# A change to a kernel

A Trainium2 kernel in Tile for eight cores. Each change is traced through the code before it is run; then its result is given, and at the end why.

## The inputs

From the reference program:

~~~python
kernel_name = 'mk_sandwich_d2_jaxref_r8_1e046e'
~~~

The reference program's inputs, by name, type and shape, before any split over the cores:

~~~text
L0_attn_x: bfloat16 [2, 512, 256]
L0_attn_wq: bfloat16 [256, 256]
L0_attn_wk: bfloat16 [64, 256]
L0_attn_wv: bfloat16 [64, 256]
L0_attn_wo: bfloat16 [256, 256]
L0_ffn_W1: bfloat16 [1024, 256]
L0_ffn_W2: bfloat16 [256, 1024]
L0_ffn_W3: bfloat16 [1024, 256]
L1_attn_Wk: bfloat16 [256, 256]
L1_attn_bk: bfloat16 [256]
L1_attn_Wv: bfloat16 [256, 256]
L1_attn_bv: bfloat16 [256]
L1_attn_Wr: bfloat16 [256, 256]
L1_attn_br: bfloat16 [256]
L1_attn_Wo: bfloat16 [256, 256]
L1_attn_bo: bfloat16 [256]
L1_attn_tmk: bfloat16 [256]
L1_attn_tmv: bfloat16 [256]
L1_attn_tmr: bfloat16 [256]
L1_attn_u: bfloat16 [256]
L1_attn_w: bfloat16 [256]
L1_ffn_gate_w: bfloat16 [256, 32]
L1_ffn_wg: bfloat16 [32, 256, 96]
L1_ffn_wu: bfloat16 [32, 256, 96]
L1_ffn_wd: bfloat16 [32, 96, 256]
L1_ffn_sg: bfloat16 [256, 704]
L1_ffn_su: bfloat16 [256, 704]
L1_ffn_sd: bfloat16 [704, 256]
L1_ffn_seg: bfloat16 [256, 1]
~~~

## The kernel

This version passes the check below.

~~~python
import ml_dtypes
import numpy as np
from contextlib import ExitStack
import concourse.bass as bass
import concourse.tile as tile
from concourse import mybir
from concourse.masks import make_identity
F32 = mybir.dt.float32
BF = mybir.dt.bfloat16
I32 = mybir.dt.int32
F16 = mybir.dt.float16
ENG = mybir.EngineType
NF = 3776
ACT = mybir.ActivationFunctionType
ALU = mybir.AluOpType
AX = mybir.AxisListType
GROUPS = [list(range(8))]
EPS = 1e-5
def input_shard_spec():
    all8 = (("core_a", "core_b", "hbm"), None)
    spec = {n: all8 for n in ("L0_ffn_W1", "L0_ffn_W3", "L0_ffn_W2", "L1_attn_Wk", "L1_attn_Wv", "L1_attn_Wr", "L1_attn_Wo")}
    spec["L0_attn_x"] = ("core_a", None, None)
    return spec
def _hadamard(n):
    h = np.ones((1, 1), np.float32)
    while h.shape[0] < n:
        h = np.block([[h, h], [h, -h]])
    return h
def kernel(tc: tile.TileContext, ins: dict, outs: list) -> None:
    nc = tc.nc
    v, a, g, t, sy = nc.vector, nc.scalar, nc.gpsimd, nc.tensor, nc.sync
    out = outs[0]
    es = ExitStack()
    with es:
        es.enter_context(tc.manual_schedule(engines={ENG.PE, ENG.Activation, ENG.DVE, ENG.SP, ENG.Pool}))
        sb = es.enter_context(tc.sbuf_pool(name="sb", bufs=1))
        wk2 = es.enter_context(tc.sbuf_pool(name="wk2", bufs=2))
        ps = es.enter_context(tc.psum_pool(name="ps", bufs=1))
        def S(shape, dt=BF, name=None):
            return sb.tile(shape, dt, name=name)
        def PG(shape, dt=F32):
            return ps.tile(shape, dt, name="pg", tag="g", bufs=4)
        def PS2(shape, dt=F32):
            return ps.tile(shape, dt, name="ps2", tag="s", bufs=2)
        x_sb = S([128, 4, 256], BF, "x_sb")
        xv = ins["L0_attn_x"][0, :, :].rearrange("(n p) d -> p n d", p=128)
        wkv_n = S([128, 256], BF, "wkv_n")
        def load_nat(name, nm, ob, eng=sy):
            tl = S([128, ob, ins[name].shape[1]], BF, nm)
            eng.dma_start(tl[:], ins[name][:, :].rearrange("(o p) i -> p o i", p=128))
            return tl
        sy.dma_start(x_sb[:, 0:2, :], xv[:, 0:2, :])
        sy.dma_start(x_sb[:, 2:4, :], xv[:, 2:4, :])
        wq_n = load_nat("L0_attn_wq", "wq_n", 2)
        sy.dma_start(wkv_n[0:64, :], ins["L0_attn_wk"][:, :])
        sy.dma_start(wkv_n[64:128, :], ins["L0_attn_wv"][:, :])
        w13_n = S([128, 2, 256], BF, "w13_n")
        sy.dma_start(w13_n[:, 0, :], ins["L0_ffn_W1"][:, :])
        sy.dma_start(w13_n[:, 1, :], ins["L0_ffn_W3"][:, :])
        w2_n = S([32, 1024], BF, "w2_n")
        sy.dma_start(w2_n[:], ins["L0_ffn_W2"][:, :])
        wt_n = S([32, 4, 256], BF, "wt_n")
        for i, nm in enumerate(("Wk", "Wv", "Wr", "Wo")):
            sy.dma_start(wt_n[:, i, :], ins["L1_attn_" + nm][:, :])
        had_d = nc.inline_tensor((_hadamard(128) / 32.0).astype(ml_dtypes.bfloat16))
        had = S([128, 128], BF, "had")
        sy.dma_start(had[:], had_d[:, :])
        cols = {}
        def load_col(nm, eng=sy):
            c = S([128, 2], BF, "c_" + nm)
            eng.dma_start(c[:], ins["L1_attn_" + nm][:].rearrange("(k p) -> p k", p=128))
            cols[nm] = c
        for nm in ("tmk", "tmv"):
            load_col(nm)
        wo_n = load_nat("L0_attn_wo", "wo_n", 2)
        bo_r = S([1, 256], BF, "bo_r")
        bz_r = S([3, 256], BF, "bz_r")
        bv_r = S([1, 256], BF, "bv_r")
        gw = S([128, 2, 33], BF, "gw")
        wgs = S([128, 32, 2, 96], BF, "wgs")
        wus = S([128, 32, 2, 96], BF, "wus")
        sgs = S([128, 2, 704], BF, "sgs")
        sus = S([128, 2, 704], BF, "sus")
        wds = S([128, 30, 256], BF, "wds")
        def load_exp(dst, nm):
            srcw = ins[nm][:, :, :].rearrange("e (p k) f -> p e (k f)", k=2)
            for q in range(4):
                sy.dma_start(dst[:, 8 * q:8 * q + 8, :, :].rearrange("p e k f -> p e (k f)"), srcw[:, 8 * q:8 * q + 8, :])
        xr0 = S([128, 256], BF, "xr0")
        js = sy.partition_id() % 4
        for m in range(4):
            sy.dma_start(xr0[32 * m:32 * m + 32, :], ins["L0_attn_x"][0, bass.ds(js * 32 + 128 * m, 32), :])
        load_exp(wgs, "L1_ffn_wg")
        def small_loads():
            for nm in ("tmr", "w", "br"):
                load_col(nm, g)
            g.dma_start(bo_r[:], ins["L1_attn_bo"][:].unsqueeze(0))
            for i, nm in enumerate(("u", "bk", "w")):
                g.dma_start(bz_r[i:i + 1, :], ins["L1_attn_" + nm][:].unsqueeze(0))
            g.dma_start(sgn[:], sgn_d[:, :])
            g.dma_start(bv_r[:], ins["L1_attn_bv"][:].unsqueeze(0))
            g.dma_start(gw[:, :, 0:32], ins["L1_ffn_gate_w"][:, :].rearrange("(p k) e -> p k e", k=2))
            g.dma_start(gw[:, :, 32:33], ins["L1_ffn_seg"][:, :].rearrange("(p k) e -> p k e", k=2))
        def late_loads():
            sy.dma_start(sgs[:], ins["L1_ffn_sg"][:, :].rearrange("(p k) f -> p k f", k=2))
            sy.dma_start(sus[:], ins["L1_ffn_su"][:, :].rearrange("(p k) f -> p k f", k=2))
            load_exp(wus, "L1_ffn_wu")
        def last_loads():
            sdv, wdv = ins["L1_ffn_sd"], ins["L1_ffn_wd"][:, :, :].rearrange("e f d -> (e f) d")
            sy.dma_start(wds[:, 0:5, :], sdv[0:640, :].rearrange("(n p) d -> p n d", p=128))
            sy.dma_start(wds[0:64, 5, :], sdv[640:704, :])
            sy.dma_start(wds[64:128, 5, :], wdv[0:64, :])
            for n0, n1 in ((0, 8), (8, 16), (16, 23)):
                sy.dma_start(wds[:, 6 + n0:6 + n1, :],
                             wdv[64 + 128 * n0:64 + 128 * n1, :].rearrange("(n p) d -> p n d", p=128))
            sy.dma_start(wds[0:64, 29, :], wdv[3008:3072, :])
        a.preload_act_table_set("natural_log_exp_and_others")
        ident = S([128, 128], BF, "ident")
        make_identity(nc, ident[:])
        tri = S([128, 128], BF, "tri")
        g.memset(tri[:], 3e38)
        g.affine_select(out=tri[:], in_=tri[:], compare_op=ALU.is_ge, fill=0.0, base=0,
                        pattern=[[1, 128]], channel_multiplier=-1)
        hz = S([128, 32], F32, "hz")
        g.memset(hz[:], 1.0)
        g.memset(hz[:, 0:8:4], 0.0)
        wqT = S([128, 2, 8, 128], BF, "wqT")
        g.memset(wqT[:, :, 4:8, :], 0.0)
        Pb = [[S([128, 8, 128], BF, f"Pa{i}"), S([128, 8, 128], BF, f"Pb{i}"), S([128, 8, 96], BF, f"Pc{i}")] for i in range(2)]
        wkT = S([128, 2, 2, 128], BF, "wkT")
        V9 = S([128, 4, 8, 9], F16, "V9")
        onesf = S([128, 128], F32, "onesf")
        ones1 = S([1, 128], BF, "ones1")
        sgn_d = nc.inline_tensor(np.repeat(np.array([[1.0], [1.0], [-1.0]], np.float32), 128, axis=1).astype(ml_dtypes.bfloat16))
        sgn = S([3, 128], BF, "sgn")
        epst = S([128, 1], F32, "epst")
        sums = S([128, 4], F32, "sums")
        hr = S([128, 72], F16, "hr")
        C = S([128, 2, 40], F32, "C")
        zer = S([128, 512], BF, "zer")
        v.memset(zer[:], 0.0)
        v.memset(epst[:], EPS)
        hl = S([128, 2], F32, "hl")
        v.memset(hl[:], 0.0)
        v.memset(hl[0:64, 0:1], 1.0)
        v.memset(hl[64:128, 1:2], 1.0)
        v.memset(hr[:, 0:8], 0.0)
        v.memset(C[:], 0.0)
        v.memset(wkT[:], 0.0)
        v.memset(wqT[:, :, 0:4, :], 0.0)
        v.memset(onesf[:], 1.0)
        v.memset(ones1[:], 1.0)
        v.memset(V9[:], 1.0)
        pid = v.partition_id()
        j = pid % 4
        b4 = (pid // 4) * 4
        isel = S([128, 160], F16, "isel")
        v.tensor_copy(isel[:, 0:128], ident[:])
        v.tensor_copy(isel[:, 128:160], ident[:, bass.ds(j * 32, 32)])
        id16 = isel[:, 0:128]
        ajunk = S([128, 512], BF, "ajunk")
        for P in Pb:
            g.memset(P[1][:, :, 0:32], 0.0)
        def warm(n, cols_=512):
            pw = PG([128, 512], F32)
            for _ in range(n):
                t.matmul(pw[:, 0:cols_], lhsT=zer[:, 0:128], rhs=zer[:, 0:cols_], start=True, stop=True)
        def small(nm):
            return wk2.tile([128, 1], F32, name=nm)
        def rsq(var, eps, tag):
            l = small(tag + "l")
            r = small(tag + "r")
            a.activation(l[:], var, ACT.Ln, bias=eps)
            a.activation(r[:], l[:], ACT.Exp, scale=-0.5)
            return r
        def stats(src, tag):
            st = wk2.tile([128, 6], F32, name=tag + "st")
            mv = wk2.tile([128, 2], F32, name=tag + "mv")
            v.bn_stats(st[:], src)
            v.bn_aggr(mv[:], st[:])
            return mv
        def ln_pair(py, xc, vx, eps, tag, mid=None):
            mv = stats(py, tag)
            r = rsq(mv[:, 1:2], eps, tag + "a")
            yc = wk2.tile([128, 256], F32, name="yc")
            v.tensor_scalar(yc[:], py, mv[:, 0:1], None, ALU.subtract)
            junk = wk2.tile([128, 256], F32, name="junk")
            c2 = small(tag + "c2")
            v.scalar_tensor_tensor(junk[:], yc[:], 2.0 / 256, xc, ALU.mult, ALU.mult, accum_out=c2[:])
            t1 = small(tag + "t1")
            v2 = S([128, 1], F32, tag + "v2")
            v.scalar_tensor_tensor(t1[:], mv[:, 1:2], r[:], c2[:], ALU.mult, ALU.add)
            v.scalar_tensor_tensor(v2[:], t1[:], r[:], vx, ALU.mult, ALU.add)
            r2 = rsq(v2[:], epst[:], tag + "b")
            xcn = S([128, 256], F32, tag + "xc")
            v.scalar_tensor_tensor(xcn[:], yc[:], r[:], xc, ALU.mult, ALU.add)
            xh = S([128, 256], F16, tag + "xh")
            v.tensor_scalar(xh[:], xcn[:], r2[:], None, ALU.mult)
            return xh, xcn, v2
        def to_feature_major(src, dst, step=False, eng=None):
            p = PG([128, 2, 128], F16)
            for k in range(2):
                in_ = src[:, k:256:2] if step else src[:, k * 128:(k + 1) * 128]
                t.transpose(p[:, k, :], in_, id16)
            if eng is v:
                v.tensor_copy(dst, p[:])
            else:
                a.copy(dst, p[:])
        mv4 = S([128, 4, 2], F32, "mv4")
        xh = S([128, 4, 256], F16, "xh")
        xT = S([128, 2, 4, 160], F16, "xT")
        wvT = S([128, 2, 64], BF, "wvT")
        Ksb = S([128, 2, 512], BF, "Ksb")
        Qsb = S([128, 2, 4, 128], BF, "Qsb")
        pt = {}
        ptile = []
        def ap_kb(kb):
            v.tensor_scalar(xh[:, kb, :], x_sb[:, kb, :], mv4[:, kb, 0:1], rs4[:, kb:kb + 1], ALU.subtract, ALU.mult)
        def tr_kb(kb):
            if kb < 2:
                ptile.append(PS2([128, 2, 512], F32))
            p = ptile[kb % 2][:, kb // 2, 0:320].rearrange("p (k f) -> p k f", k=2)
            for k in range(2):
                t.matmul(p[:, k, :], lhsT=xh[:, kb, k * 128:(k + 1) * 128], rhs=isel[:], start=True, stop=True)
            pt[kb] = p
        def ev(kb, eng):
            (v.tensor_copy if eng is v else a.copy)(xT[:, :, kb, :], pt[kb])
        def k_proj(s, b0, b1, eng):
            p = PG([128, 512], F32)
            n = 128 * (b1 - b0)
            for k in range(2):
                t.matmul(p[:, 0:n].rearrange("p (b c) -> p b c", c=128), lhsT=wkT[:, k, s, :], rhs=xT[:, k, b0:b1, 0:128],
                         start=(k == 0), stop=(k == 1))
            dst = Ksb[:, s, 128 * b0:128 * b1]
            if eng is v:
                v.tensor_scalar(dst, p[:, 0:n], kb1[:], None, ALU.add)
            else:
                a.activation(dst, p[:, 0:n], ACT.Identity, bias=kb1[:])
        def q_proj(s, eng):
            p = PG([128, 4, 128], F32)
            for gg in range(4):
                for k in range(2):
                    t.matmul(p[:, gg, :].rearrange("p (m r) -> p m r", r=32), lhsT=wqT[:, k, 4 * s + gg, :],
                             rhs=xT[:, k, :, 128:160], start=(k == 0), stop=(k == 1))
            (v.tensor_copy if eng is v else a.copy)(Qsb[:, s, :, :], p[:])
        kb1 = S([128, 1], F32, "kb1")
        v.tensor_reduce(kb1[:], ident[:, 8:128:32], axis=AX.X, op=ALU.add)
        mask = S([128, 32], BF, "mask")
        v.tensor_copy(mask[:], tri[:, bass.ds(j * 32, 32)])
        pwq = {}
        def wq_tr(s):
            p = PG([128, 2, 128], BF)
            for k in range(2):
                t.transpose(p[:, k, :], wq_n[:, s, k * 128:(k + 1) * 128], ident[:])
            pwq[s] = p
        def wq_sign(s):
            for k in range(2):
                a.activation(wqT[:, k, 4 * s:4 * s + 4, :].rearrange("p g (r w) -> p r g w", w=32)[:, :, :, 0:8],
                             pwq[s][:, k, :].rearrange("p (r g d) -> p r g d", g=4, d=8), ACT.Sign)
        def bn(kb):
            st = wk2.tile([128, 6], F32, name="st4", bufs=4)
            v.bn_stats(st[:], x_sb[:, kb, :])
            return st
        lr = S([128, 4], F32, "lr")
        rs4 = S([128, 4], F32, "rs4")
        def rsq2(k0):
            a.activation(lr[:, k0:k0 + 2], mv4[:, k0:k0 + 2, 1], ACT.Ln, bias=epst[:])
            a.activation(rs4[:, k0:k0 + 2], lr[:, k0:k0 + 2], ACT.Exp, scale=-0.5)
        warm(7)
        a.activation(ajunk[:], wq_n[:].rearrange("p o i -> p (o i)"), ACT.Abs, accum_out=sums[:, 0:1])
        for k0 in (0, 2):
            sts = [bn(k0), bn(k0 + 1)]
            for i in range(2):
                v.bn_aggr(mv4[:, k0 + i, :], sts[i][:])
        rsq2(0)
        rsq2(2)
        wq_tr(0)
        pkv = PG([128, 2, 128], BF)
        for k in range(2):
            t.transpose(pkv[:, k, :], wkv_n[:, k * 128:(k + 1) * 128], ident[:])
        wq_tr(1)
        for kb in range(4):
            ap_kb(kb)
            tr_kb(kb)
        a.activation(wkT[:].rearrange("p k s (r w) -> p k (s r) w", w=32)[:, :, :, 0:8],
                     pkv[:, :, 0:64].rearrange("p k (h d) -> p k h d", d=8), ACT.Sign)
        wq_sign(0)
        ev(0, a)
        ev(2, a)
        a.activation(ajunk[:, 0:256], wkv_n[:], ACT.Abs, accum_out=sums[:, 3:4])
        ev(1, v)
        ev(3, v)
        k_proj(0, 0, 1, v)
        wq_sign(1)
        v.tensor_scalar(sums[:, 1:3], hl[:], sums[:, 3:4], None, ALU.mult)
        q_proj(0, a)
        psm = PG([128, 4], F32)
        t.matmul(psm[:, 0:3], lhsT=onesf[:], rhs=sums[:, 0:3], start=True, stop=True)
        scl = S([128, 4], F32, "scl")
        v.tensor_scalar(scl[:, 1:3], psm[:, 1:3], 1.0 / 16384, EPS, ALU.mult, ALU.max)
        v.tensor_scalar(scl[:, 0:1], psm[:, 0:1], 1.0 / 65536, EPS, ALU.mult, ALU.max)
        esc = S([128, 1], F32, "esc")
        v.scalar_tensor_tensor(esc[:], scl[:, 0:1], float(1.0 / np.sqrt(8.0)), scl[:, 1:2], ALU.mult, ALU.mult)
        fi = S([1, 1], I32, "fi")
        v.tensor_scalar(fi[:], esc[0:1, :], float(60.0 / 524288), None, ALU.is_gt)
        k_proj(0, 1, 4, v)
        a.activation(wvT[:], pkv[:, :, 64:128], ACT.Sign)
        flag = nc.values_load(fi[0:1, 0:1], engines=[ENG.PE, ENG.DVE], min_val=0, max_val=1)
        def v_proj():
            p = PG([128, 4, 64], F32)
            for kb in range(4):
                for k in range(2):
                    t.matmul(p[:, kb, :], lhsT=xT[:, k, kb, 0:128], rhs=wvT[:, k, :], start=(k == 0), stop=(k == 1))
            v.tensor_copy(V9[:, :, :, 0:8], p[:].rearrange("p n (h d) -> p n h d", d=8))
        Mk = S([128, 512], F32, "Mk")
        mx = S([128, 2, 4, 4], F32, "mx")
        Lm = S([128, 128], BF, "Lm")
        def row_max(s):
            chain = tc.alloc_semaphore(f"chain{s}")
            n_ = [0]
            def seq(eng, ins_fn):
                eng.wait_ge(chain, n_[0])
                ins_fn().then_inc(chain, 1)
                n_[0] += 1
            pslow = PG([128, 512], F32)
            with tc.If(flag > 0):
                done = {}
                with tc.tile_critical(name=f"rowmax{s}", done=done):
                    for kb in range(4 if s == 0 else 0):
                        seq(v, lambda: v.memset(Lm[:], 0.0))
                        if kb:
                            seq(v, lambda: v.memset(Lm[:, 0:32 * kb], -1e30))
                        seq(v, lambda: v.tensor_scalar(Lm[:, 32 * kb:32 * kb + 32], mask[:], 0.5, -1e30, ALU.is_lt, ALU.mult))
                        seq(t, lambda: t.matmul(pslow[:, 0:128], lhsT=Lm[:], rhs=ident[:], start=True, stop=True))
                        seq(v, lambda: v.tensor_copy(Mk[:, kb * 128:(kb + 1) * 128], pslow[:, 0:128]))
                    for r in range(4):
                        for gg in range(4):
                            seq(t, lambda: t.matmul(pslow[:], lhsT=Qsb[32 * r:32 * r + 9, s, gg, :],
                                                    rhs=Ksb[32 * r:32 * r + 9, s, :], start=True, stop=True,
                                                    tile_position=(32 * r, 0)))
                            seq(v, lambda: v.tensor_tensor(pslow[:], pslow[:], Mk[:], ALU.add))
                            seq(v, lambda: v.tensor_reduce(mx[:, s, r, gg:gg + 1], pslow[:], axis=AX.X, op=ALU.max))
                    for gg in range(4):
                        seq(v, lambda: v.memset(Lm[:], 0.0))
                        seq(v, lambda: v.tensor_scalar(Lm[:, 8:128:32], mx[:, s, :, gg], -1.0, None, ALU.mult))
                        seq(t, lambda: t.matmul(pslow[:, 0:128], lhsT=Lm[:], rhs=ident[:], start=True, stop=True))
                        seq(v, lambda: v.tensor_tensor(Qsb[:, s, gg, :], Qsb[:, s, gg, :], pslow[:, 0:128], ALU.add))
                    done[(chain, n_[0])] = [Qsb, Ksb, mx, Mk, Lm, pslow, ident] + ([mask] if s == 0 else [])
        row_max(0)
        fill = []
        xc0 = S([128, 256], F32, "xc0")
        mv0 = S([128, 2], F32, "mv0")
        epsa = S([128, 1], F32, "epsa")
        def f_res2():
            st = wk2.tile([128, 6], F32, name="st0")
            v.bn_stats(st[:], xr0[:])
            v.bn_aggr(mv0[:], st[:])
            v.tensor_scalar(xc0[:], xr0[:], mv0[:, 0:1], None, ALU.subtract)
        def f_voA():
            v.tensor_reduce(sums[:, 3:4], wo_n[:].rearrange("p o i -> p (o i)"), axis=AX.X, op=ALU.add,
                            apply_absolute_value=True)
        def f_vo():
            p = PG([128, 1], F32)
            t.matmul(p[:], lhsT=onesf[:], rhs=sums[:, 3:4], start=True, stop=True)
            v.tensor_scalar(scl[:, 3:4], p[:], 1.0 / 65536, EPS, ALU.mult, ALU.max)
            vo = small("vo")
            v.tensor_tensor(vo[:], scl[:, 2:3], scl[:, 3:4], ALU.mult)
            v.tensor_tensor(vo[:], vo[:], vo[:], ALU.mult)
            v.reciprocal(vo[:], vo[:])
            v.tensor_scalar(epsa[:], vo[:], EPS, None, ALU.mult)
        snd = S([128, 1152], BF, "snd")
        rcv = S([128, 8, 1152], BF, "rcv")
        s13 = snd[:, 0:512].rearrange("p (w k f) -> p w k f", w=2, k=2)
        s2 = snd[:, 512:768].bitcast(F16)
        s4 = snd[:, 768:1152].rearrange("p (i k f) -> p i k f", i=6, k=2)
        w2f = [S([128, 8, 32], F32 if i < 3 else F16, f"w2f{i}") for i in range(4)]
        tms = S([128, 4, 2], F32, "tms")
        for i, nm in enumerate(("tmk", "tmv")):
            g.tensor_copy(tms[:, 2 * i, :], cols[nm][:])
            g.tensor_scalar(tms[:, 2 * i + 1, :], cols[nm][:], -1.0, 1.0, ALU.mult, ALU.add)
        def f_w2():
            p = PG([128, 8, 32], BF)
            for hi in range(8):
                t.transpose(p[:, hi, :], w2_n[:, hi * 128:(hi + 1) * 128], ident[0:32, 0:32])
            v.tensor_copy(w2f[0][:], p[:])
            for i, d in enumerate((4, 2, 1)):
                cv = w2f[i][:].rearrange("p (x two d) f -> p x two d f", two=2, d=d)
                nv = w2f[i + 1][:].rearrange("p (x two d) f -> p x two d f", two=2, d=d)
                if d == 4:
                    A_, B_, C_, D_ = cv[:, 0, 0], cv[:, 0, 1], nv[:, 0, 0], nv[:, 0, 1]
                else:
                    A_, B_, C_, D_ = cv[:, :, 0], cv[:, :, 1], nv[:, :, 0], nv[:, :, 1]
                g.tensor_tensor(C_, A_, B_, ALU.add)
                g.tensor_tensor(D_, A_, B_, ALU.subtract)
        def f_w2h():
            p = PG([128, 256], F32)
            t.matmul(p[:], lhsT=had[:], rhs=w2f[3][:].rearrange("p a b -> p (a b)"), start=True, stop=True)
            v.tensor_copy(s2, p[:])
        def f_w13():
            p = PG([128, 2, 2, 128], BF)
            for w in range(2):
                for k in range(2):
                    t.transpose(p[:, w, k, :], w13_n[:, w, k * 128:(k + 1) * 128], ident[:])
            v.tensor_copy(s13, p[:])
        def f_wt():
            p = PG([128, 4, 2, 32], BF)
            for w in range(4):
                for k in range(2):
                    t.transpose(p[:, w, k, :], wt_n[:, w, k * 128:(k + 1) * 128], ident[0:32, 0:32])
            for w in range(2):
                v.tensor_tensor(s4[:, 2 * w:2 * w + 2], p[:, w].unsqueeze(1).to_broadcast([128, 2, 2, 32]),
                                tms[:, 2 * w:2 * w + 2, :].unsqueeze(3).to_broadcast([128, 2, 2, 32]), ALU.mult)
            v.tensor_copy(s4[:, 4:6], p[:, 2:4])
        n2w = S([128, 2], F32, "n2w")
        n64w = S([128, 2], F32, "n64w")
        brf = S([128, 2], F32, "brf")
        tmr = S([128, 2], F32, "tmr")
        def consts():
            g.tensor_scalar(n2w[:], cols["w"][:], -2.0, None, ALU.mult)
            g.tensor_scalar(n64w[:], cols["w"][:], -64.0, None, ALU.mult)
            g.tensor_copy(brf[:], cols["br"][:])
            g.tensor_copy(tmr[:], cols["tmr"][:])
        def f_send():
            with tc.collective(replica_groups=GROUPS, shared_outs=[rcv[:]], sems=1) as cc:
                (rs,) = cc.sems
                inc = cc.remote_dma_broadcast_einops(rcv[:], snd[:], remote_sem=rs, repeat="R p f -> S p R f")
                cc.wait_inc(rs, inc, acquire=[rcv[:]])
            sy.dma_start(gate[:], rcv[0:1, 7, 1150:1152])
            late_loads()
            small_loads()
            consts()
        gate = S([1, 2], BF, "gate")
        def W13(w, k, hb):
            return rcv[:, hb, (2 * w + k) * 128:(2 * w + k + 1) * 128]
        def W2P(hi):
            return rcv[:, :, 512 + 32 * hi:512 + 32 * hi + 32].bitcast(F16)
        wts = S([128, 10, 256], BF, "wts")
        def f_wts():
            g.tensor_copy(wts[:].rearrange("p i (r f) -> p r i f", r=8),
                          rcv[:, :, 768:1088].rearrange("p r (i f) -> p r i f", f=32))
        def WTl(i, k, h):
            return wts[:, 2 * i + k, h * 128:(h + 1) * 128]
        def WTr(i, k):
            o = 768 + (2 * i + k) * 32
            return rcv[:, :, o:o + 32]
        po = {}
        groups = [(s, rp) for s in range(2) for rp in range(2)]
        items = [(gi, it) for gi in range(4) for it in ((0, 1, 2), (0, 2, 1))[gi % 2]]
        sc_t = {}
        parts = [[(0, 0, 128)], [(1, 32, 96)], [(2, 64, 64), (3, 96, 32)]]
        def scores(n):
            gi, it = items[n]
            s, rp = groups[gi]
            pss = PS2([128, 2, 512], F32)
            o = 0
            w = sum(x_[2] for x_ in parts[it])
            for kb, q0, nq in parts[it]:
                for r2 in range(2):
                    r = 2 * rp + r2
                    t.matmul(pss[:, r2, 0:4 * w].rearrange("p (g q) -> p g q", g=4)[:, :, o:o + nq],
                             lhsT=Ksb[32 * r:32 * r + 9, s, kb * 128:(kb + 1) * 128],
                             rhs=Qsb[32 * r:32 * r + 9, s, :, q0:128],
                             start=True, stop=True, tile_position=(32 * r, 0))
                o += nq
            sc_t[n] = pss
        def softexp(n):
            gi, it = items[n]
            w = (128, 96, 96)[it]
            P = Pb[gi % 2][it]
            o = (0, 32, 0)[it]
            a.activation(P[:, :, o:o + w].rearrange("p (r g) q -> p r g q", r=2),
                         sc_t[n][:, :, 0:4 * w].rearrange("p r (g q) -> p r g q", g=4), ACT.Exp, scale=esc[:])
            if it < 2:
                d = P[:, :, o:o + 32]
                v.tensor_tensor(d, d, mask[:].unsqueeze(1).to_broadcast([128, 8, 32]), ALU.min)
            else:
                for c in (0, 64):
                    d = P[:, :, c:c + 32]
                    v.tensor_tensor(d, d, mask[:].unsqueeze(1).to_broadcast([128, 8, 32]), ALU.min)
        def av(n):
            gi, it = items[n]
            s, rp = groups[gi]
            if n % 6 == 0:
                po[s] = ps.tile([128, 4, 4, 9], F32, name="po", tag="g", bufs=4)
            P = Pb[gi % 2][it]
            for h in range(8):
                r, gg = 2 * rp + h // 4, h % 4
                if it < 2:
                    t.matmul(po[s][:, r, gg, :], lhsT=P[:, h, :], rhs=V9[:, it, 4 * s + r, :], start=(n % 6 == 0 and h == 0),
                             stop=(n % 6 == 5 and h == 7))
                else:
                    t.matmul(po[s][64:128, r, gg, :], lhsT=P[:, h, 0:64], rhs=V9[:, 2, 4 * s + r, :], start=False, stop=False,
                             tile_position=(0, 64))
                    t.matmul(po[s][96:128, r, gg, :], lhsT=P[:, h, 64:96], rhs=V9[:, 3, 4 * s + r, :], start=False, stop=False,
                             tile_position=(0, 96))
        at = S([128, 2, 16, 8], F16, "at")
        atT = S([128, 2, 128], F16, "atT")
        pat = {}
        def norm(s):
            rec = wk2.tile([128, 16], F32, name="rec")
            pv_ = po[s][:].rearrange("p r g e -> p (r g) e")
            v.reciprocal(rec[:], pv_[:, :, 8])
            v.tensor_tensor(at[:, s], pv_[:, :, 0:8], rec[:].unsqueeze(2).to_broadcast([128, 16, 8]), ALU.mult)
        def norm_t(s):
            p = PG([128, 128], F16)
            t.transpose(p[:], at[:, s].rearrange("p h d -> p (h d)"), id16)
            v.tensor_copy(atT[:, s, :], p[:])
        woT = S([128, 2, 256], BF, "woT")
        pwo = {}
        def f_wo():
            pwo[0] = PG([128, 2, 256], BF)
            for k in range(2):
                for s in range(2):
                    t.transpose(pwo[0][:, k, s * 128:(s + 1) * 128], wo_n[:, s, k * 128:(k + 1) * 128], ident[:])
        fillers = {0: [v_proj, lambda: q_proj(1, v)], 1: [lambda: k_proj(1, 0, 4, v)], 2: [f_w2, f_w13],
                   3: [f_wt, lambda: row_max(1)], 4: [f_voA],
                   5: [f_w2h, f_send, f_wts], 6: [f_res2], 7: [lambda: norm(0), f_vo], 8: [lambda: norm_t(0)], 10: [f_wo]}
        scores(0)
        scores(1)
        for n in range(12):
            softexp(n)
            if n + 2 < 12:
                scores(n + 2)
            if n > 0:
                av(n - 1)
            for f in fillers.get(n, []):
                f()
        a.activation(woT[:], pwo[0][:], ACT.Sign)
        av(11)
        warm(2)
        norm(1)
        norm_t(1)
        warm(1)
        py = PG([128, 256], F32)
        for k in range(2):
            t.matmul(py[:], lhsT=atT[:, k, :], rhs=woT[:, k, :], start=(k == 0), stop=(k == 1))
        warm(6)
        xh1, xc1, v1_ = ln_pair(py[:], xc0[:], mv0[:, 1:2], epsa[:], "n1")
        a.preload_act_table(ACT.Silu)
        xT1 = S([128, 2, 128], F16, "xT1")
        to_feature_major(xh1[:], xT1[:], eng=v)
        hT = S([128, 8, 128], BF, "hT")
        for half in range(2):
            p = PS2([128, 2, 4, 128], F32)
            for q in range(2):
                for wi in range(2):
                    for hb in (2 * q, 2 * q + 1):
                        for k in range(2):
                            t.matmul(p[:, wi, hb, :], lhsT=W13(wi, k, 4 * half + hb), rhs=xT1[:, k, :], start=(k == 0), stop=(k == 1))
            for q in range(2):
                sl = wk2.tile([128, 2, 128], F32, name="sl", bufs=4)
                a.activation(sl[:], p[:, 0, 2 * q:2 * q + 2], ACT.Silu)
                h0 = 4 * half + 2 * q
                v.tensor_tensor(hT[:, h0:h0 + 2, :], sl[:], p[:, 1, 2 * q:2 * q + 2], ALU.mult)
        a.preload_act_table_set("natural_log_exp_and_others")
        py = PG([128, 256], F32)
        for hb in range(8):
            t.matmul(py[:], lhsT=hT[:, hb, :], rhs=W2P(hb), start=(hb == 0), stop=(hb == 7))
        hmask = S([128, 8], F32, "hmask")
        v.tensor_copy(hmask[:], hz[:, bass.ds(j * 8, 8)])
        xh2, xc2, v2_ = ln_pair(py[:], xc1[:], v1_[:], epst[:], "n2")
        XP = S([128, 2, 4, 33], F16, "XP")
        p = PG([128, 2, 128], F16)
        for k in range(2):
            t.transpose(p[:, k, :], xh2[:, k * 128:(k + 1) * 128], id16)
        hs = S([128, 2, 4], F16, "hs")
        v.tensor_copy(hs[:], p[:].rearrange("p k (m r) -> p k m r", r=32)[:, :, :, 31])
        v.tensor_copy(XP[:, :, :, 1:33], p[:].rearrange("p k (m r) -> p k m r", r=32))
        with tc.collective(replica_groups=GROUPS, shared_outs=[hr[:, 8:72]], sems=1) as cc:
            (rs,) = cc.sems
            inc = cc.remote_dma_broadcast_einops(hr[:, 8:72].rearrange("p (s f) -> p s f", s=8),
                                                 hs[:].rearrange("p k m -> p (k m)"), remote_sem=rs,
                                                 repeat="R p f -> S p R f")
            cc.wait_inc(rs, inc, acquire=[hr[:, 8:72]])
        slot = b4 + (j + 3) % 4
        hbase = slot * 8 + (j + 3) // 4 + 7
        hx = S([128, 2, 4], F16, "hx")
        v.tensor_tensor(hx[:], hr[:, bass.ds(hbase, 8)].rearrange("p (k m) -> p k m", k=2),
                        hmask[:].rearrange("p (k m) -> p k m", k=2), ALU.mult)
        v.tensor_copy(XP[:, :, :, 0], hx[:])
        pk = PG([128, 2, 128], F32)
        pv = PG([128, 2, 128], F32)
        for (pp, wp) in ((pk, 0), (pv, 2)):
            for h in range(2):
                o_ = pp[:, h, :].rearrange("p (m r) -> p m r", r=32)
                br_, rh = (bz_r, sgn[:]) if wp == 0 else (bv_r, ones1[:])
                t.matmul(pp[:, h, :], lhsT=br_[:, h * 128:(h + 1) * 128], rhs=rh, start=(h == 0), stop=False)
                for k in range(2):
                    t.matmul(o_, lhsT=WTl(wp, k, h), rhs=XP[:, k, :, 1:33], start=False, stop=False)
                for k in range(2):
                    t.matmul(o_[:, :, 1:32], lhsT=WTl(wp + 1, k, h), rhs=XP[:, k, :, 1:32], start=False, stop=False)
            for h in range(2):
                o_ = pp[:, h, :].rearrange("p (m r) -> p m r", r=32)
                for k in range(2):
                    t.matmul(o_[:, :, 0], lhsT=WTl(wp + 1, k, h), rhs=hx[:, k, :], start=False, stop=(k == 1 and h == 1))
        dm = S([128, 2, 128], F32, "dm")
        ym = S([128, 2, 128], F32, "ym")
        D = S([128, 2, 2, 128], F32, "D")
        E1 = S([128, 2, 128], F32, "E1")
        ysum = S([128, 8], F32, "ysum")
        cs = S([128, 3, 8], F32, "cs")
        e1m = S([128, 8], F32, "e1m")
        E1v = E1[:].rearrange("p h (m r) -> p (h m) r", r=32)
        E1f = E1[:].rearrange("p h c -> p (h c)")
        v.tensor_scalar(dm[:], pk[:], 0.0, None, ALU.min)
        v.tensor_scalar(ym[:], pk[:], 0.0, None, ALU.max)
        a.activation(D[:, 1], dm[:], ACT.Exp)
        for h in range(2):
            a.activation(E1[:, h, :], ym[:, h, :], ACT.Exp, scale=-1.0, bias=n2w[:, h:h + 1])
        v.tensor_reduce(ysum[:], ym[:].rearrange("p h (m r) -> p (h m) r", r=32), axis=AX.X, op=ALU.add)
        v.tensor_tensor(D[:, 0], pv[:], D[:, 1], ALU.mult)
        v.tensor_tensor(e1m[:], E1v[:, :, 0], hmask[:], ALU.mult)
        v.memset(E1v[:, :, 0], 0.0)
        dx = S([128, 2, 4, 32], F32, "dx")
        rin = S([128, 2, 4, 32], BF, "rin")
        g.tensor_tensor(dx[:], XP[:, :, :, 1:33], XP[:, :, :, 0:32], ALU.subtract)
        for k in range(2):
            g.tensor_scalar(dx[:, k], dx[:, k], tmr[:, k:k + 1], None, ALU.mult)
        g.tensor_tensor(rin[:], dx[:], XP[:, :, :, 0:32], ALU.add)
        for h in range(2):
            a.activation(cs[:, 2, 4 * h:4 * h + 4], ysum[:, 4 * h:4 * h + 4], ACT.Exp, scale=-1.0, bias=n64w[:, h:h + 1])
        A = S([128, 2, 256], F32, "A")
        for q in range(2):
            v.tensor_tensor_scan(A[:, q, :], E1f, D[:, q].rearrange("p h c -> p (h c)"), 0.0, ALU.mult, ALU.add)
        v.tensor_copy(cs[:, 0:2, :], A[:].rearrange("p q (n r) -> p q n r", r=32)[:, :, :, 31])
        cr = S([128, 8, 24], F32, "cr")
        with tc.collective(replica_groups=GROUPS, shared_outs=[cr[:]], sems=1) as cc:
            (rs,) = cc.sems
            inc = cc.remote_dma_broadcast_einops(cr[:], cs[:].rearrange("p q n -> p (q n)"), remote_sem=rs,
                                                 repeat="R p f -> S p R f")
            rf = rin[:].rearrange("p k m r -> p k (m r)")
            sg = S([128, 2, 128], F32, "sg")
            sgb = S([128, 2, 128], BF, "sgb")
            a.activation(sg[:], rf, ACT.Exp, scale=-1.0)
            a.activation(sg[:], sg[:], ACT.Ln, bias=onesf[:, 0:1])
            a.activation(sgb[:], sg[:], ACT.Exp, scale=-1.0)
            rsl = S([128, 2, 128], BF, "rsl")
            g.tensor_tensor(rsl[:], sgb[:], rf, ALU.mult)
            pr = PG([128, 2, 128], F32)
            for h in range(2):
                for k in range(2):
                    t.matmul(pr[:, h, :], lhsT=WTl(4, k, h), rhs=rsl[:, k, :], start=(k == 0), stop=(k == 1))
            rr = S([128, 2, 128], F32, "rr")
            for h in range(2):
                a.activation(rr[:, h, :], pr[:, h, :], ACT.Identity, bias=brf[:, h:h + 1])
            cc.wait_inc(rs, inc, acquire=[cr[:]])
        warm(6)
        gate2 = S([1, 2], F32, "gate2")
        sy.dma_start(gate2[:], cr[0:1, 7, 22:24])
        last_loads()
        ct = S([128, 3, 8, 4], F32, "ct")
        v.tensor_copy(ct[:], cr[:, bass.ds(b4, 4), :].rearrange("p j (q n) -> p q n j", q=3))
        v.memset(ct[:, 2, 0:8:4, 0:1], 0.0)
        for q in range(2):
            v.tensor_tensor_scan(C[:, q, 1:33], ct[:, 2].rearrange("p n j -> p (n j)"),
                                 ct[:, q].rearrange("p n j -> p (n j)"), 0.0, ALU.mult, ALU.add)
        inj = S([128, 2, 8], F32, "inj")
        v.tensor_tensor(inj[:], C[:, :, bass.ds(j, 32)].rearrange("p q (n f) -> p q n f", f=4)[:, :, :, 0],
                        e1m[:].unsqueeze(1).to_broadcast([128, 2, 8]), ALU.mult)
        Dv = D[:].rearrange("p q h (m r) -> p q (h m) r", r=32)[:, :, :, 0]
        v.tensor_tensor(Dv, Dv, inj[:], ALU.add)
        A2 = S([128, 2, 256], F32, "A2")
        rb = S([128, 256], F32, "rb")
        ar = S([128, 256], F32, "ar")
        wr = S([128, 2, 128], BF, "wr")
        v.tensor_tensor_scan(A2[:, 1, :], E1f, D[:, 1].rearrange("p h c -> p (h c)"), 0.0, ALU.mult, ALU.add)
        a.activation(rb[:], A2[:, 1, :], ACT.Ln)
        a.activation(rb[:], rb[:], ACT.Exp, scale=-1.0)
        v.tensor_tensor_scan(A2[:, 0, :], E1f, D[:, 0].rearrange("p h c -> p (h c)"), 0.0, ALU.mult, ALU.add)
        v.tensor_tensor(ar[:], A2[:, 0, :], rr[:].rearrange("p h c -> p (h c)"), ALU.mult)
        v.tensor_tensor(wr[:].rearrange("p h c -> p (h c)"), ar[:], rb[:], ALU.mult)
        py = PG([128, 256], F32)
        t.matmul(py[:], lhsT=ones1[:], rhs=bo_r[:], start=True, stop=False)
        for h in range(2):
            t.matmul(py[:], lhsT=wr[:, h, :], rhs=WTr(5, h), start=False, stop=(h == 1))
        warm(7)
        xh3, xc3, v3_ = ln_pair(py[:], xc2[:], v2_[:], epst[:], "n3")
        a.preload_act_table(ACT.Silu)
        xT3 = S([128, 2, 128], F16, "xT3")
        to_feature_major(xh3[:], xT3[:], step=True, eng=v)
        x3 = S([128, 256], F32, "x3")
        g.tensor_scalar(x3[:], xc3[:], mv0[:, 0:1], None, ALU.add)
        pg_ = PG([128, 33], F32)
        for k in range(2):
            t.matmul(pg_[:], lhsT=xT3[:, k, :], rhs=gw[:, k, :], start=(k == 0), stop=(k == 1))
        chunks = [("s", 0, 352), ("s", 352, 352)] + [("e", e, 96 * min(5, 32 - e)) for e in range(0, 32, 5)]
        offs = [0]
        for c_ in chunks:
            offs.append(offs[-1] + c_[2])
        pgus = {}
        def gate_up(ci):
            kind, o, w = chunks[ci]
            if ci == 2:
                pgu = (PG([128, 512], F32), PG([128, 512], F32))
            else:
                pt_ = PS2([128, 2, 512], F32)
                pgu = (pt_[:, 0], pt_[:, 1])
            for wi, (we, ws) in enumerate(((wgs, sgs), (wus, sus))):
                for k in range(2):
                    rhs = ws[:, k, o:o + w] if kind == "s" else we[:, o:o + w // 96, k, :]
                    t.matmul(pgu[wi][:, 0:w], lhsT=xT3[:, k, :], rhs=rhs, start=(k == 0), stop=(k == 1))
            pgus[ci] = pgu
        h_all = S([128, NF], BF, "h_all")
        s1s = {}
        def silu(ci):
            w = chunks[ci][2]
            s1 = wk2.tile([128, 480], F32, name="s1", bufs=3)
            a.activation(s1[:, 0:w], pgus[ci][0][:, 0:w], ACT.Silu)
            s1s[ci] = s1
        def muls(ci):
            kind, o, w = chunks[ci]
            pu, s1 = pgus[ci][1], s1s[ci]
            if kind == "s":
                v.scalar_tensor_tensor(h_all[:, offs[ci]:offs[ci] + w], pu[:, 0:w], sig[:], s1[:, 0:w], ALU.mult, ALU.mult)
            else:
                for i in range(w // 96):
                    v.scalar_tensor_tensor(h_all[:, offs[ci] + 96 * i:offs[ci] + 96 * i + 96], pu[:, 96 * i:96 * i + 96],
                                           cw[:, o + i:o + i + 1], s1[:, 96 * i:96 * i + 96], ALU.mult, ALU.mult)
        tgroups = [(b, min(4, 30 - b)) for b in range(0, 30, 4)]
        hTs = {}
        def trans(ti, dve=False):
            b0, nb = tgroups[ti]
            p = PG([128, 4, 128], BF)
            hTm = wk2.tile([128, 4, 128], BF, name="hTm", bufs=3)
            for i in range(nb):
                m = min(128, NF - (b0 + i) * 128)
                t.transpose(p[0:m, i, :], h_all[:, (b0 + i) * 128:(b0 + i) * 128 + m], ident[:])
            full = nb if (b0 + nb) * 128 <= NF else nb - 1
            cp = v.tensor_copy if dve else a.copy
            cp(hTm[:, 0:full], p[:, 0:full])
            if full < nb:
                cp(hTm[0:64, full], p[0:64, full])
            hTs[ti] = hTm
        pacc = PG([128, 256], F32)
        def down(ti):
            b0, nb = tgroups[ti]
            for i in range(nb):
                m = min(128, NF - (b0 + i) * 128)
                t.matmul(pacc[:], lhsT=hTs[ti][0:m, i, :], rhs=wds[0:m, b0 + i, :], start=(ti == 0 and i == 0),
                         stop=(ti == len(tgroups) - 1 and i == nb - 1))
        gate_up(0)
        lg = S([128, 33], F32, "lg")
        v.tensor_copy(lg[:], pg_[:])
        m8 = S([128, 8], F32, "m8")
        v.max(m8[:], lg[:, 0:32])
        nm = S([128, 1], F32, "nm")
        v.tensor_scalar(nm[:], m8[:, 0:1], -0.5, None, ALU.mult)
        th = S([128, 33], F32, "th")
        a.activation(th[:, 32:33], lg[:, 32:33], ACT.Tanh, scale=0.5)
        a.activation(th[:, 0:32], lg[:, 0:32], ACT.Tanh, scale=0.5, bias=nm[:])
        sig = S([128, 1], F32, "sig")
        v.tensor_scalar(sig[:], th[:, 32:33], 0.5, 0.5, ALU.mult, ALU.add)
        gate_up(1)
        gate_up(2)
        silu(0)
        silu(1)
        silu(2)
        muls(0)
        cd = S([128, 32], F32, "cd")
        v.tensor_scalar(cd[:], th[:, 0:32], -1.0, 1.0, ALU.mult, ALU.add)
        v.reciprocal(cd[:], cd[:])
        ce = S([128, 32], F32, "ce")
        v.scalar_tensor_tensor(ce[:], th[:, 0:32], 1.0, cd[:], ALU.add, ALU.mult)
        cm = S([128, 32], F32, "cm")
        csum = S([128, 1], F32, "csum")
        v.scalar_tensor_tensor(cm[:], lg[:, 0:32], m8[:, 3:4], ce[:], ALU.is_ge, ALU.mult, accum_out=csum[:])
        v.reciprocal(csum[:], csum[:])
        cw = S([128, 32], F32, "cw")
        v.tensor_scalar(cw[:], cm[:], csum[:], None, ALU.mult)
        nt = 0
        nd = 0
        muls(1)
        nch = len(chunks)
        for ci in range(2, nch):
            if ci + 1 < nch:
                gate_up(ci + 1)
                silu(ci + 1)
            muls(ci)
            nt0 = nt
            while nt < len(tgroups) and (tgroups[nt][0] + tgroups[nt][1]) * 128 <= offs[ci]:
                trans(nt)
                nt += 1
            while nd < nt0:
                down(nd)
                nd += 1
        while nt < len(tgroups):
            if nd < nt - 1:
                down(nd)
                nd += 1
            trans(nt, nt == len(tgroups) - 1)
            nt += 1
        a.preload_act_table_set("natural_log_exp_and_others")
        while nd < nt:
            down(nd)
            nd += 1
        mv = stats(pacc[:], "n4")
        r = rsq(mv[:, 1:2], epst[:], "n4a")
        yc = wk2.tile([128, 256], F32, name="yc")
        v.tensor_scalar(yc[:], pacc[:], mv[:, 0:1], None, ALU.subtract)
        xo = S([128, 256], BF, "xo")
        v.scalar_tensor_tensor(xo[:], yc[:], r[:], x3[:], ALU.mult, ALU.add)
        og = S([128, 8, 256], BF, "og")
        with tc.collective(replica_groups=GROUPS, shared_outs=[og[:]], sems=2) as cc:
            incs = [cc.remote_dma_broadcast_einops(og[64 * q:64 * q + 64], xo[64 * q:64 * q + 64, :], remote_sem=cc.sems[q],
                                                   repeat="R p f -> S p R f") for q in range(2)]
            for q in range(2):
                cc.wait_inc(cc.sems[q], incs[q], acquire=[og[64 * q:64 * q + 64]])
                for m in (2 * q, 2 * q + 1):
                    for bb in range(2):
                        eng = sy if bb == 0 else a
                        eng.dma_start(out[bb, 128 * m:128 * m + 128, :].rearrange("(jj r) d -> r jj d", r=32),
                                      og[32 * m:32 * m + 32, 4 * bb:4 * bb + 4, :])
~~~

## The check

Each version is built for the chip and then run in the instruction-level simulator with its race detector on. The run must end, and the outputs must be finite and agree with the reference within bounds. A version can fail by a data race, a semaphore race, a deadlock, NaN or inf, wrong values, a read of memory that it has not written, or a refusal by the build. The simulator fills memory that was never written with NaN and refuses most reads of bytes that still belong to an earlier tile. Tile gives a tile its slot at its first write; tiles of one tag take their slots in the order in which the code first writes them, while other ready work may be reordered; a deadlock over slots is found when the kernel is built.

## Change 1, to the kernel above

~~~diff
--- before.py
+++ after.py
@@ -86,11 +86,11 @@
             srcw = ins[nm][:, :, :].rearrange("e (p k) f -> p e (k f)", k=2)
             for q in range(4):
                 sy.dma_start(dst[:, 8 * q:8 * q + 8, :, :].rearrange("p e k f -> p e (k f)"), srcw[:, 8 * q:8 * q + 8, :])
+        load_exp(wgs, "L1_ffn_wg")
         xr0 = S([128, 256], BF, "xr0")
         js = sy.partition_id() % 4
         for m in range(4):
             sy.dma_start(xr0[32 * m:32 * m + 32, :], ins["L0_attn_x"][0, bass.ds(js * 32 + 128 * m, 32), :])
-        load_exp(wgs, "L1_ffn_wg")
         def small_loads():
             for nm in ("tmr", "w", "br"):
                 load_col(nm, g)
@@ -126,7 +126,7 @@
         g.memset(hz[:, 0:8:4], 0.0)
         wqT = S([128, 2, 8, 128], BF, "wqT")
         g.memset(wqT[:, :, 4:8, :], 0.0)
-        Pb = [[S([128, 8, 128], BF, f"Pa{i}"), S([128, 8, 128], BF, f"Pb{i}"), S([128, 8, 96], BF, f"Pc{i}")] for i in range(2)]
+        Pb = [[S([128, 8, 128], BF, f"Pa{i}"), S([128, 8, 128], BF, f"Pb{i}"), S([128, 8, 160], BF, f"Pc{i}"), S([128, 8, 128], BF, f"Pd{i}")] for i in range(2)]
         wkT = S([128, 2, 2, 128], BF, "wkT")
         V9 = S([128, 4, 8, 9], F16, "V9")
         onesf = S([128, 128], F32, "onesf")
@@ -140,10 +140,6 @@
         zer = S([128, 512], BF, "zer")
         v.memset(zer[:], 0.0)
         v.memset(epst[:], EPS)
-        hl = S([128, 2], F32, "hl")
-        v.memset(hl[:], 0.0)
-        v.memset(hl[0:64, 0:1], 1.0)
-        v.memset(hl[64:128, 1:2], 1.0)
         v.memset(hr[:, 0:8], 0.0)
         v.memset(C[:], 0.0)
         v.memset(wkT[:], 0.0)
@@ -161,6 +157,8 @@
         ajunk = S([128, 512], BF, "ajunk")
         for P in Pb:
             g.memset(P[1][:, :, 0:32], 0.0)
+            g.memset(P[2][:, :, 0:64], 0.0)
+            g.memset(P[3][:, :, 0:96], 0.0)
         def warm(n, cols_=512):
             pw = PG([128, 512], F32)
             for _ in range(n):
@@ -213,13 +211,10 @@
         Ksb = S([128, 2, 512], BF, "Ksb")
         Qsb = S([128, 2, 4, 128], BF, "Qsb")
         pt = {}
-        ptile = []
         def ap_kb(kb):
             v.tensor_scalar(xh[:, kb, :], x_sb[:, kb, :], mv4[:, kb, 0:1], rs4[:, kb:kb + 1], ALU.subtract, ALU.mult)
         def tr_kb(kb):
-            if kb < 2:
-                ptile.append(PS2([128, 2, 512], F32))
-            p = ptile[kb % 2][:, kb // 2, 0:320].rearrange("p (k f) -> p k f", k=2)
+            p = (PS2([128, 2, 512], F32)[:, 0] if kb < 2 else PG([128, 512], F32))[:, 0:320].rearrange("p (k f) -> p k f", k=2)
             for k in range(2):
                 t.matmul(p[:, k, :], lhsT=xh[:, kb, k * 128:(k + 1) * 128], rhs=isel[:], start=True, stop=True)
             pt[kb] = p
@@ -247,16 +242,14 @@
         v.tensor_reduce(kb1[:], ident[:, 8:128:32], axis=AX.X, op=ALU.add)
         mask = S([128, 32], BF, "mask")
         v.tensor_copy(mask[:], tri[:, bass.ds(j * 32, 32)])
-        pwq = {}
-        def wq_tr(s):
-            p = PG([128, 2, 128], BF)
+        pw = PG([128, 6, 128], BF)
+        def w_tr(i, src):
             for k in range(2):
-                t.transpose(p[:, k, :], wq_n[:, s, k * 128:(k + 1) * 128], ident[:])
-            pwq[s] = p
+                t.transpose(pw[:, 2 * i + k, :], src[:, k * 128:(k + 1) * 128], ident[:])
         def wq_sign(s):
             for k in range(2):
                 a.activation(wqT[:, k, 4 * s:4 * s + 4, :].rearrange("p g (r w) -> p r g w", w=32)[:, :, :, 0:8],
-                             pwq[s][:, k, :].rearrange("p (r g d) -> p r g d", g=4, d=8), ACT.Sign)
+                             pw[:, 2 * s + k, :].rearrange("p (r g d) -> p r g d", g=4, d=8), ACT.Sign)
         def bn(kb):
             st = wk2.tile([128, 6], F32, name="st4", bufs=4)
             v.bn_stats(st[:], x_sb[:, kb, :])
@@ -267,45 +260,52 @@
             a.activation(lr[:, k0:k0 + 2], mv4[:, k0:k0 + 2, 1], ACT.Ln, bias=epst[:])
             a.activation(rs4[:, k0:k0 + 2], lr[:, k0:k0 + 2], ACT.Exp, scale=-0.5)
         warm(7)
-        a.activation(ajunk[:], wq_n[:].rearrange("p o i -> p (o i)"), ACT.Abs, accum_out=sums[:, 0:1])
+        wqf = wq_n[:].rearrange("p o i -> p (o i)")
         for k0 in (0, 2):
             sts = [bn(k0), bn(k0 + 1)]
             for i in range(2):
                 v.bn_aggr(mv4[:, k0 + i, :], sts[i][:])
+        a.activation(ajunk[:, 0:256], wqf[:, 0:256], ACT.Abs, accum_out=sums[:, 0:1])
         rsq2(0)
+        a.activation(ajunk[:, 256:512], wqf[:, 256:512], ACT.Abs, accum_out=sums[:, 1:2])
         rsq2(2)
-        wq_tr(0)
-        pkv = PG([128, 2, 128], BF)
-        for k in range(2):
-            t.transpose(pkv[:, k, :], wkv_n[:, k * 128:(k + 1) * 128], ident[:])
-        wq_tr(1)
-        for kb in range(4):
-            ap_kb(kb)
-            tr_kb(kb)
+        w_tr(0, wq_n[:, 0])
+        w_tr(1, wq_n[:, 1])
+        w_tr(2, wkv_n)
+        a.activation(ajunk[:, 0:256], wkv_n[:], ACT.Abs, accum_out=sums[:, 2:3])
+        ap_kb(0)
+        tr_kb(0)
         a.activation(wkT[:].rearrange("p k s (r w) -> p k (s r) w", w=32)[:, :, :, 0:8],
-                     pkv[:, :, 0:64].rearrange("p k (h d) -> p k h d", d=8), ACT.Sign)
+                     pw[:, 4:6, 0:64].rearrange("p k (h d) -> p k h d", d=8), ACT.Sign)
         wq_sign(0)
         ev(0, a)
+        ap_kb(1)
+        tr_kb(1)
+        ap_kb(2)
+        tr_kb(2)
         ev(2, a)
-        a.activation(ajunk[:, 0:256], wkv_n[:], ACT.Abs, accum_out=sums[:, 3:4])
-        ev(1, v)
-        ev(3, v)
-        k_proj(0, 0, 1, v)
-        wq_sign(1)
-        v.tensor_scalar(sums[:, 1:3], hl[:], sums[:, 3:4], None, ALU.mult)
-        q_proj(0, a)
         psm = PG([128, 4], F32)
-        t.matmul(psm[:, 0:3], lhsT=onesf[:], rhs=sums[:, 0:3], start=True, stop=True)
+        t.matmul(psm[:, 0:1], lhsT=onesf[:], rhs=sums[:, 0:1], start=True, stop=False)
+        t.matmul(psm[:, 0:1], lhsT=onesf[:], rhs=sums[:, 1:2], start=False, stop=True)
+        for i in range(2):
+            t.matmul(psm[:, 1 + i:2 + i], lhsT=onesf[64 * i:64 * i + 64, :], rhs=sums[64 * i:64 * i + 64, 2:3], start=True, stop=True)
+        ap_kb(3)
+        tr_kb(3)
         scl = S([128, 4], F32, "scl")
         v.tensor_scalar(scl[:, 1:3], psm[:, 1:3], 1.0 / 16384, EPS, ALU.mult, ALU.max)
         v.tensor_scalar(scl[:, 0:1], psm[:, 0:1], 1.0 / 65536, EPS, ALU.mult, ALU.max)
+        ev(1, v)
         esc = S([128, 1], F32, "esc")
         v.scalar_tensor_tensor(esc[:], scl[:, 0:1], float(1.0 / np.sqrt(8.0)), scl[:, 1:2], ALU.mult, ALU.mult)
+        ev(3, v)
         fi = S([1, 1], I32, "fi")
         v.tensor_scalar(fi[:], esc[0:1, :], float(60.0 / 524288), None, ALU.is_gt)
+        k_proj(0, 0, 1, v)
+        wq_sign(1)
+        a.activation(wvT[:], pw[:, 4:6, 64:128], ACT.Sign)
+        q_proj(0, a)
         k_proj(0, 1, 4, v)
-        a.activation(wvT[:], pkv[:, :, 64:128], ACT.Sign)
-        flag = nc.values_load(fi[0:1, 0:1], engines=[ENG.PE, ENG.DVE], min_val=0, max_val=1)
+        flag = nc.values_load(fi[0:1, 0:1], engines=[ENG.PE, ENG.DVE])
         def v_proj():
             p = PG([128, 4, 64], F32)
             for kb in range(4):
@@ -467,16 +467,16 @@
             gi, it = items[n]
             w = (128, 96, 96)[it]
             P = Pb[gi % 2][it]
-            o = (0, 32, 0)[it]
+            o = (0, 32, 64)[it]
             a.activation(P[:, :, o:o + w].rearrange("p (r g) q -> p r g q", r=2),
                          sc_t[n][:, :, 0:4 * w].rearrange("p r (g q) -> p r g q", g=4), ACT.Exp, scale=esc[:])
             if it < 2:
                 d = P[:, :, o:o + 32]
                 v.tensor_tensor(d, d, mask[:].unsqueeze(1).to_broadcast([128, 8, 32]), ALU.min)
             else:
-                for c in (0, 64):
-                    d = P[:, :, c:c + 32]
-                    v.tensor_tensor(d, d, mask[:].unsqueeze(1).to_broadcast([128, 8, 32]), ALU.min)
+                Pd = Pb[gi % 2][3]
+                for d, c in ((P[:, :, 64:96], 64), (Pd[:, :, 96:128], 128)):
+                    v.tensor_tensor(d, P[:, :, c:c + 32], mask[:].unsqueeze(1).to_broadcast([128, 8, 32]), ALU.min)
         def av(n):
             gi, it = items[n]
             s, rp = groups[gi]
@@ -489,10 +489,8 @@
                     t.matmul(po[s][:, r, gg, :], lhsT=P[:, h, :], rhs=V9[:, it, 4 * s + r, :], start=(n % 6 == 0 and h == 0),
                              stop=(n % 6 == 5 and h == 7))
                 else:
-                    t.matmul(po[s][64:128, r, gg, :], lhsT=P[:, h, 0:64], rhs=V9[:, 2, 4 * s + r, :], start=False, stop=False,
-                             tile_position=(0, 64))
-                    t.matmul(po[s][96:128, r, gg, :], lhsT=P[:, h, 64:96], rhs=V9[:, 3, 4 * s + r, :], start=False, stop=False,
-                             tile_position=(0, 96))
+                    t.matmul(po[s][:, r, gg, :], lhsT=P[:, h, 0:128], rhs=V9[:, 2, 4 * s + r, :], start=False, stop=False)
+                    t.matmul(po[s][:, r, gg, :], lhsT=Pb[gi % 2][3][:, h, :], rhs=V9[:, 3, 4 * s + r, :], start=False, stop=False)
         at = S([128, 2, 16, 8], F16, "at")
         atT = S([128, 2, 128], F16, "atT")
         pat = {}
~~~

### Trace

1. The hunks in diff order.
 - `load_exp(wgs, "L1_ffn_wg")` moves ahead of the four `xr0` loads on the SP queue.
 - `Pc{i}` widens from 96 to 160 columns, and `Pd{i}` [128, 8, 128] is added.
 - `hl` and its three memsets go. Two Pool memsets per `P` are added.
 - `ptile` goes. `tr_kb` takes an "s" tile for kb 0 and 1 and a "g" tile for kb 2 and 3.
 - `pwq` and `pkv` merge into one "g" tile, `pw` [128, 6, 128] BF.
 - The front section is reordered. `sums` columns 0, 1 and 2 get new meanings, and `psm` is filled by four matmuls instead of one.
 - `values_load` loses its bounds.
 - `softexp` and `av` for it == 2 use zero-padded full-width operands instead of column tiles.

2. Moved load. `load_exp` and `wgs` are both defined above the new call. `xr0` is first read in `f_res2`, filler 6, and Tile orders that read after its DMAs. Only latency changes, so this closes.

3. Space. Pc grows by 8·64·2 = 1024 bytes twice and Pd adds 2048 bytes twice, 6144 bytes per partition in all. The largest tiles are `rcv` 18432, `wds` 15360, `wgs` and `wus` 12288 each, `h_all` 7552, `wts` 5120, and `wqT` and `og` 4096 each. With the remaining tiles the estimate is near 165 KiB, against about 208 KiB usable. The limit is not close.

4. Padded probabilities. For it == 2, `parts[2]` gives kb 2 at score columns 0:64 and kb 3 at 64:96. With o = 64 and w = 96, Exp writes P columns 64:160, so kb 2 lands in 64:128 and kb 3 in 128:160. The mask step writes `P[:, :, 64:96]` in place and `Pd[:, :, 96:128]` from `P[:, :, 128:160]`. `av` reads `P[:, h, 0:128]`: columns 0:64 come from the new memset and 64:128 from Exp. It reads all of Pd: 0:96 from the memset and 96:128 from the min. Every byte is written before its read. Query columns 64:128 for kb 2 and 96:128 for kb 3 match the old output partitions 64:128 and 96:128. The zero rows add 0 elsewhere.

5. Accumulation flags in `po`. Only n % 6 == 0, h == 0 starts, and it clears the bank's bits. Trip n = 0 writes r = 0, 1 and n = 3 writes r = 2, 3, both with it == 0 at full width, so each column is overwritten first. In trip n = 2 the padded matmuls add onto set bits. Trip n = 5 is it == 1 and carries the stop. This closes.

6. "g" slots, four in number. In order of first write: warm, `pw`, the kb 2 tile, `psm`, the kb 3 tile, `k_proj(0,0,1)`. Can the sixth tile deadlock, if it takes the slot of `pw`? The last readers of `pw` are `wq_sign(1)` and the `wvT` Sign on ACT. Before them ACT has only the Abs, rsq, Sign and `ev` work of kb 0 and 2, none of which needs `k_proj(0,0,1)`. No cycle arises even under strict rotation. The kb 3 tile needs only warm's slot.

7. "s" slots. kb 0 and kb 1 take the two slots. `scores(0)` follows `ev(0, a)` and `ev(1, v)`, so both are released. The view `[:, 0][:, 0:320]` is 1280 bytes in one bank.

8. `pw`. 6·128·2 = 1536 bytes fit one bank. Blocks 0–3 hold the wq transposes and 4, 5 the wkv ones. `wq_sign(s)` reads block 2s + k and `wkT` reads `pw[:, 4:6, 0:64]`. All six transposes precede the reads. The `pw` inside `warm` is a local name. This closes.

9. Sums. `sums[:, 0:1]` and `[:, 1:2]` hold the two halves of wq and `[:, 2:3]` holds wkv, all written by ACT accumulators. Column 3 is still written by `f_voA` before `f_vo` reads it. In `psm`, column 0 is a started and then accumulated pair. The later `start=True` writes clear bits only, and column 0 is already complete. With correct execution, psm[:, 1] sums partitions 0–63 (wk) and psm[:, 2] sums 64–127 (wv), which is what `hl` gave.

10. Engine placement of those two matmuls. The lines are `t.matmul(psm[:, 1 + i:2 + i], lhsT=onesf[64 * i:64 * i + 64, :], rhs=sums[64 * i:64 * i + 64, 2:3], ...)`. For i = 0 the operands start at partition 0 with K = 64. For i = 1 they start at partition 64. The row position comes from the operands' start partition, so the two run in row tiles 0 and 64 of one tiling mode. Both outputs cover partitions 0–127 of the single bank of `psm`, at columns 1 and 2. Are they ordered? Both are PE instructions and no semaphore stands between them. The Trainium skill (TensorE: Matmul & The Clock Gate) says matmuls in distinct row groups run concurrently, a few ns apart, and complete in program order. Completion order does not stop them overlapping.

11. Does the overlap matter when the columns differ? The Trainium skill (PSUM — Partial Sum Buffer) says different row tiles cannot access the same PSUM bank at the same time and that software must synchronise them. It measured two such writes into one bank and quadrant as an error at four or more fp32 columns, and as silently wrong sums at one or two. Here N is 1. Tile gives two TensorE instructions in one bank queue order only, which does not cover row tiles.

12. Do other lines share the pattern? In `scores`, row tile 32·r writes `pss[:, r2]`, so each row tile has its own bank. `row_max` orders its matmuls with `chain`. The K = 1, 3, 32 and last K = 64 matmuls all start at partition 0. The removed `hl` form used one K = 128 matmul. The pair on `psm` is the only place where two unsynchronised row tiles meet in one bank.

13. Rest of the reorder. PE runs tr 0, 1, 2, then the `psm` group, then tr 3. DVE does `ap_kb(3)` before `scl`, and nothing on DVE ahead of it needs tr 3. `q_proj(0, a)` comes after all four `ev` writes of `xT`. `flag > 0` needs no bounds to select the branch. What the builder does with missing bounds is not shown, and no fault follows from the printed lines.

14. Weighing. The padding, slots, sums and layout all hold. The remaining fault is the pair of 64-row matmuls into the `psm` bank, with nothing ordering the two row tiles. It stands on every core and comes early, before `scl`. The forecast is a PSUM bank conflict between the i = 0 and i = 1 writes. The reservation is whether the detector models row tiles of one engine as concurrent; if it does not, the values come out right.

Verdict before the run: it fails with a data race (chance of passing: 40 in 100).

### Result

The version failed with a data race.

~~~text
concourse.bass_interp.WorkerRaceCondition: Worker process crashed during simulation: 1 (exit code 1), 2 (exit code 1), 3 (exit code 1), 4 (exit code 1), 5 (exit code 1), 6 (exit code 1), 7 (exit code 1), 8 (exit code 1)
Worker 1 raised bass_rust.PsumBankConflict: PSUM bank conflict (core 0): PE WRITE(pg_269) and the earlier PE WRITE(pg_269) both use PSUM bank 2, partitions 0-31, and nothing orders them: the earlier instruction is PE instruction #41 and engine PE is only synchronized with PE instructions through #0. PSUM collision: two Tensor Engine matmuls from different row tiles (stationary operands at SBUF partitions 0 and 64, tiling mode 64x128) write the same PSUM bank quadrant (partitions 0-127 and 0-127) without ordering. The PE array runs different row tiles of one tiling mode concurrently; on trn2 th [cut]
Prior Instruction I-272 :  PE Matmult wait:S[Activation_88]>=7 out=[dt.float32@pg_269_set+1:[[4, 128], [1, 1]]] in=[dt.float32@sums_181_set+2:[[4, 64], [1, 1]], dt.float32@onesf_176_set:[[128, 64], [1, 128]]] start_tensor_calc=True stop_tensor_calc=True tile_size=(64, 128) tile_position=(0, 0)  layer=timed_kernel
Current Instruction I-273 :  PE Matmult out=[dt.float32@pg_269_set+2:[[4, 128], [1, 1]]] in=[dt.float32@sums_181_set+258:[[4, 64], [1, 1]], dt.float32@onesf_176_set+8192:[[128, 64], [1, 128]]] start_tensor_calc=True stop_tensor_calc=True tile_size=(64, 128) tile_position=(64, 0)  update:S[PE_88]+=4 layer=timed_kernel
Prior Instruction Traceback:
File "kernel.py", line 291, in kernel
t.matmul(psm[:, 1 + i:2 + i], lhsT=onesf[64 * i:64 * i + 64, :], rhs=sums[64 * i:64 * i + 64, 2:3], start=True, stop=True)
~~~

## Trying a fix

Steps 10 and 11 found this fault. Prior I-272 is the i = 0 matmul, tile_position (0, 0), writing pg_269 column 1; current I-273 is i = 1, position (64, 0), column 2. Both use bank 2, and I-273 carries no wait.

~~~diff
--- before.py
+++ after.py
@@ -141,4 +141,5 @@
         v.memset(zer[:], 0.0)
         v.memset(epst[:], EPS)
+        v.memset(sums[:], 0.0)
         v.memset(hr[:, 0:8], 0.0)
         v.memset(C[:], 0.0)
@@ -273,5 +274,7 @@
         w_tr(1, wq_n[:, 1])
         w_tr(2, wkv_n)
-        a.activation(ajunk[:, 0:256], wkv_n[:], ACT.Abs, accum_out=sums[:, 2:3])
+        for i in range(2):
+            a.activation(ajunk[64 * i:64 * i + 64, 0:256], wkv_n[64 * i:64 * i + 64, :], ACT.Abs,
+                         accum_out=sums[64 * i:64 * i + 64, 2 + i:3 + i])
         ap_kb(0)
         tr_kb(0)
@@ -288,6 +291,5 @@
         t.matmul(psm[:, 0:1], lhsT=onesf[:], rhs=sums[:, 0:1], start=True, stop=False)
         t.matmul(psm[:, 0:1], lhsT=onesf[:], rhs=sums[:, 1:2], start=False, stop=True)
-        for i in range(2):
-            t.matmul(psm[:, 1 + i:2 + i], lhsT=onesf[64 * i:64 * i + 64, :], rhs=sums[64 * i:64 * i + 64, 2:3], start=True, stop=True)
+        t.matmul(psm[:, 1:3], lhsT=onesf[:], rhs=sums[:, 2:4], start=True, stop=True)
         ap_kb(3)
         tr_kb(3)
~~~

One K = 128 matmul now fills psm columns 1 and 2, so no second row tile remains. Each half of wkv_n sums into its own column, and the memset supplies zeros in the other half. f_voA rewrites column 3 only after that read. No tile or slot is added. The remaining risks are the half-partition accumulator writes and a fault later in the kernel, such as the unbounded values_load; both look small. Chance of passing: 85 in 100.

The patched version passed the check.

The run confirms that the patched version passes the whole check; it was not run on a chip. The patch cures the fault: `psm` keeps its three columns, now filled by three matmuls that all read 128 rows, so no second row tile exists. It costs one more ACT activation and one `sums` memset, and wkv's sum now sits in two columns. That memset was not tested alone.

## Why change 1 failed

The rule is in the Trainium skill (PSUM — Partial Sum Buffer): different row tiles may not access one bank at the same time, and software must order them. Before the change, `hl` did the selecting and a single K = 128 matmul filled all three columns.

A chip may be harmed too: that page measured silently wrong sums at one or two fp32 columns per matmul, and each write here has one.

The trace in hindsight. The forecast was right. Steps 10 and 11 decided it, and step 12 adds that `scores` gives each row tile its own bank and that `row_max` uses `chain`, which agrees with the code. The K = 32 matmuls of step 12 are the 32-row transposes in `f_w2` and `f_wt`, which do start at partition 0.

The result settles the reservation of step 14: the detector does treat row tiles of one engine as concurrent. The patched version keeps the padding, the slots and the unbounded `values_load`, and so bears out steps 4 to 8 and 13 for this check. Step 3's 165 KiB is too low: the printed shapes, with the `wk2` buffers counted, add up to more than 180 KiB, which is still under about 208 KiB.

To carry over. When a matmul is split so that its operands start at different SBUF partitions, check whether the resulting row tiles of one tiling mode write the same PSUM bank and quadrant with no wait or explicit drain between them; disjoint columns and PE queue order do not protect them.
